# A change to a kernel

A Trainium2 kernel in raw Bass. Each change is traced through the code before it is run; then its result is given, and at the end why.

## The inputs

From the reference program:

~~~python
kernel_name = 'mk_perceiver_d2_seqx_r4_be4b20'
~~~

The reference program's inputs, by name, type and shape:

~~~text
x: float32 [1, 256, 512]
ctx_512: float32 [1, 4096, 128]
L0_xattn_Wq: float32 [512, 512]
L0_xattn_Wkv_expand: float32 [1024, 128]
L0_xattn_Wout: float32 [512, 512]
L0_attn_Wq: float32 [512, 512]
L0_attn_bq: float32 [512]
L0_attn_Wk: float32 [128, 512]
L0_attn_bk: float32 [128]
L0_attn_Wv: float32 [128, 512]
L0_attn_bv: float32 [128]
L0_attn_Wo: float32 [512, 512]
L0_attn_bo: float32 [512]
L0_attn_qn_w: float32 [32]
L0_attn_kn_w: float32 [32]
L0_attn_scale: float32 []
L0_ffn_router_w: float32 [32, 512]
L0_ffn_w_gate: float32 [32, 512, 192]
L0_ffn_w_up: float32 [32, 512, 192]
L0_ffn_w_down: float32 [32, 192, 512]
L1_xattn_Wq: float32 [2048, 512]
L1_xattn_w_kc_q: float32 [16, 128, 384]
L1_xattn_w_kc_kv: float32 [16, 128, 128]
L1_xattn_W_qr: float32 [16, 384, 64]
L1_xattn_W_kr: float32 [16, 128, 64]
L1_xattn_Wo: float32 [512, 2048]
L1_attn_W_in: float32 [512, 2320]
L1_attn_conv_w: float32 [4, 1280]
L1_attn_conv_b: float32 [1280]
L1_attn_dt_bias: float32 [16]
L1_attn_A_log: float32 [16]
L1_attn_D: float32 [16]
L1_attn_norm_scale: float32 [1024]
L1_attn_W_out: float32 [1024, 512]
L1_ffn_w_gate_up: float32 [2816, 512]
L1_ffn_w_down: float32 [512, 1408]
~~~

## The kernel

This version passes the check below. Parts that the changes do not touch are left out, as marked.

~~~python
from contextlib import ExitStack
import concourse.bass as bass
from concourse import mybir
P = 128
D = 512
KT = D // P
T = 256
NT = T // P
CD = 128
L = 4096
NH, HD = 16, 32
KVH = 4
HALF = HD // 2
WINDOW = 64
CAUSAL = 3 * P
KEYS = (slice(0, P), slice(P, 3 * P))
QKV = (NH + 2 * KVH) * HD
LN_EPS, RMS_EPS = 1e-5, 1e-8
NEG = -1e30
NE, TOPK, FI = 32, 8, 192
XH, XK, XQ, XR = 16, 128, 384, 64
QT = XQ // P
LEFT = P // 2
CH = 512
NCH = L // CH
DI, DS, SH, HP, CONV = 1024, 128, 16, 64, 4
XBC = DI + 2 * DS
CT = XBC // P
IT = DI // P
DIN = DI + XBC + SH
FF = 1408
GT, DT, FT = 2 * FF // P, D // P, FF // P
FC = FF // 4
FR = FC // (2 * FF // P)
QMAX, QEPS = 127.0, 1e-8
ROUND = 1.5 * 2 ** 23
RB1, RB2 = 2 * FF // XH, D // XH
BLOCKS = KT * GT + FT * DT
BG = 8
STORES = 16 * (KT + DT + 2)
PAIRS = NE // 2
# ... lines 42 to 44 left out
ALU = mybir.AluOpType
ACT = mybir.ActivationFunctionType
AX = mybir.AxisListType
class Chain:
    def __init__(self, engine, sem):
        self.engine, self.sem, self.n, self.base = engine, sem, 0, 0
    def __call__(self, instruction):
        instruction.then_inc(self.sem, 1)
        self.n += 1
        self.engine.wait_ge(self.sem, self.base + self.n)
class Marks:
    def __init__(self, sem, **counts):
        self.sem, self.before, n = sem, {}, 0
        for name, count in counts.items():
            self.before[name] = n
            n += count
    def at(self, name, k):
        return self.before[name] + k
def perceiver(nc, a, out):
    ctx = ExitStack()
    with ctx:
        def sb(name, shape, dt=F32, at=ctx):
            return at.enter_context(nc.sbuf_tensor(name, shape, dt))
        def sem(name):
            return ctx.enter_context(nc.semaphore(name))
        PS = ctx.enter_context(nc.psum_tensor("PS", [P, 8, 512], F32))
# ... lines 71 to 80 left out
        early = ExitStack()
        kvr = sb("kvr", [P, L // P, CD], F32, early)
        xH = sb("xH", [P, KT, T], F32R, early)
        xL = sb("xL", [P, KT, T], F32R, early)
# ... lines 85 to 89 left out
        CC = 8
        arena = ExitStack()
        A = lambda n, s, d=F32: sb(n, s, d, arena)
# ... lines 93 to 98 left out
        sm = A("sm", [P, 2, 4, CAUSAL]); pr = A("pr", [P, 2, 4, CAUSAL])
        nmx = A("nmx", [P, 2, NT, 4]); sums = A("sums", [P, NT, NH]); rec = A("rec", [P, NT, NH])
        PT = A("PT", [P, 4, 3, P])
# ... lines 102 to 121 left out
        w_rows = nc.dram_tensor("w_rows", [NE, T], F32)
        arena.close()
        arena = ExitStack()
        kvH, kvL = (A(n, [P, L // P, CD], F32R) for n in ("kvH", "kvL"))
        kvTH, kvTL = (A(n, [P, L], F32R) for n in ("kvTH", "kvTL"))
        qp = A("qp", [P, XH, T])
# ... lines 128 to 143 left out
        blocks = nc.dram_tensor("blocks", [P, BLOCKS, P], BF16)
        s_rows = nc.dram_tensor("s_rows", [2 * FF + D], F32)
# ... lines 146 to 160 left out
        after = A("after", [P, P]); upto = A("upto", [P, T]); gm = A("gm", [P, 3 * P])
# ... lines 162 to 180 left out
        q_ps = sem("q_ps"); q_ready = sem("q_ready")
        s_ps = sem("s_ps"); s_masked = sem("s_masked"); max_ready = sem("max_ready"); p_ready = sem("p_ready")
        pT_ps = sem("pT_ps"); pT_even = sem("pT_even"); pT_odd = sem("pT_odd"); o_ps = sem("o_ps")
        on_ready = sem("on_ready"); oT_ps = sem("oT_ps"); oT_ready = sem("oT_ready"); proj_ps = sem("proj_ps")
# ... lines 185 to 192 left out
        wT_ps = sem("wT_ps"); wT_ready = sem("wT_ready"); w_stored = sem("w_stored")
        kvT_ps = sem("kvT_ps"); kvTH_ready = sem("kvTH_ready"); kvTL_ready = sem("kvTL_ready"); kvH_ready = sem("kvH_ready"); kvL_ready = sem("kvL_ready")
        qtab_in = sem("qtab_in")
        wqX_in, kcq_in, wr2_in, wo2_in = ([sem(f"{n}{b}") for b in range(2)] for n in ("wqX_in", "kcq_in", "wr2_in", "wo2_in"))
# ... lines 197 to 221 left out
        def wait(eng, s, value):
            if not (isinstance(value, int) and value <= 0):
                eng.wait_ge(s, value)
        def pairs(eng, step, first=1):
            for i in range(first):
                for b in range(2):
                    step(2 * i + b, i, b)
            with eng.Fori(first, PAIRS // 2 - 1) as i:
                for b in range(2):
                    step(i * 2 + b, i, b)
            for b in range(2):
                step(PAIRS - 2 + b, PAIRS // 2 - 1, b)
        block = ctx.enter_context(nc.Block())
        def ctx_chunk(sp, c):
            rows = slice(c * CC * P, (c + 1) * CC * P)
            sp.dma_start(craw[:, c % 2], a["ctx"][rows].rearrange("(t p) d -> p t d", p=P)).then_inc(ctx_in[c % 2], 16)
            sp.dma_start(ccos[:, c % 2], a["cosK"][rows].rearrange("(t p) d -> p t d", p=P)).then_inc(ctx_in[c % 2], 16)
            sp.dma_start(csin[:, c % 2], a["sinK"][rows].rearrange("(t p) d -> p t d", p=P)).then_inc(ctx_in[c % 2], 16)
        @block.sync
        def _(sp):
# ... lines 242 to 260 left out
            def expert_weights(n, i, b):
                wait(sp, d_ready, n - 1)
                wait(sp, wL_ready, 2 * n - 2)
                sp.dma_start(rawG[:, b], a["wg"][n]).then_inc(raw_in[b], 16)
                sp.dma_start(rawU[:, b], a["wu"][n]).then_inc(raw_in[b], 16)
                sp.dma_start(rawD[:, b], a["wd"][n]).then_inc(raw_in[b], 16)
# ... lines 267 to 272 left out
            def token_weights(n, i, b):
                wait(sp, hw_ready, n - 1)
                for m in range(2):
                    sp.dma_start(wb[:, b, m], w_rows[2 * n + m].partition_broadcast(P)).then_inc(wb_in[b], 16)
                    sp.dma_start(wb[64 * m:64 * m + 64, b, 2], w_rows[2 * n + m].partition_broadcast(64)).then_inc(wb_in[b], 16)
# ... lines 278 to 291 left out
            def load_wq(n, i, b):
                sp.dma_start(wqX[:, b], a["wqX"][n].rearrange("p (k n) -> p k n", k=KT)).then_inc(wqX_in[b], 16)
            def load_kcq(n, i, b):
                sp.dma_start(kcq[:, b], a["kcq"][n]).then_inc(kcq_in[b], 16)
            def load_rank(n, i, b):
                sp.dma_start(wqr[:, b], a["wqr"][n].rearrange("p (k n) -> p k n", k=QT)).then_inc(wr2_in[b], 16)
                sp.dma_start(wkr[:, b], a["wkr"][n]).then_inc(wr2_in[b], 16)
# ... lines 299 to 305 left out
            def head_loads(n, i, b):
                if not (isinstance(n, int) and n + 2 >= XH):
                    sp.wait_ge(p1_done, n + 1)
                    load_wq(n + 2, i + 1, b)
                if not (isinstance(n, int) and (n + 1 >= XH or n == 0)):
                    sp.wait_ge(p2_done, n)
                    load_kcq(n + 1, i + b, 1 - b)
                if not (isinstance(n, int) and n < 2):
                    sp.wait_ge(p4_done, n - 2)
                    load_rank(n - 1, i + b - 1, 1 - b)
# ... lines 316 to 318 left out
            def load_out(n, b):
                sp.dma_start(kcv[:, b], a["kcv"][n]).then_inc(wo2_in[b], 16)
                sp.dma_start(woX[:, b], a["woX"][n]).then_inc(wo2_in[b], 16)
            sp.wait_ge(qp_ready, XH)
            def load_rows(n):
                sp.dma_start(wrow1[:], a["w1"].rearrange("(n p j) d -> n p j d", n=XH, j=2)[n]).then_inc(wrow_in, 16)
                for t in range(DT):
                    sp.dma_start(wrow2[t * (RB2 // DT):(t + 1) * (RB2 // DT)], a["w2"].rearrange("(n r t) d -> n t r d", n=XH, t=DT)[n][t]).then_inc(wrow_in, 16)
            def rows1(n, k):
                return blocks[:, k * GT:(k + 1) * GT].rearrange("(n r) t d -> n r (t d)", n=XH)[n]
            def rows2(n, t):
                return blocks[:, KT * GT:].rearrange("(n r) (m t) d -> n t r m d", n=XH, t=DT)[n][t]
            scales1 = s_rows[0:2 * FF].rearrange("(n p j) -> n p j", n=XH, j=2)
            scales2 = s_rows[2 * FF:].rearrange("(n p j) -> n p j", n=XH, j=1)
            def store_rows(n):
                for k in range(KT):
                    sp.dma_start(rows1(n, k), wint1[:, :, k * P:(k + 1) * P]).then_inc(wint_stored, 16)
                for t in range(DT):
                    sp.dma_start(rows2(n, t), wint2[t * (RB2 // DT):(t + 1) * (RB2 // DT)].rearrange("p (m d) -> p m d", d=P)).then_inc(wint_stored, 16)
                sp.dma_start(scales1[n], wscale[:, 0:2]).then_inc(wint_stored, 16)
                sp.dma_start(scales2[n], wscale[0:RB2, 2:3]).then_inc(wint_stored, 16)
            for b in range(2):
                load_out(b, b)
            load_rows(0)
            sp.wait_ge(kvL_ready, 1)
            sp.dma_start(win[:], a["win"].rearrange("(k p) n -> p k n", p=P)).then_inc(win_in, 16)
            def out_loads(n, i, b):
                last = isinstance(n, int) and n + 1 >= XH
                sp.wait_ge(wint_ready, n + 1)
                if not last:
                    load_rows(n + 1)
                store_rows(n)
                if not (isinstance(n, int) and (n == 0 or last)):
                    sp.wait_ge(oX_ps, n * NT)
                    load_out(n + 1, 1 - b)
# ... lines 354 to 373 left out
        def _(pool):
# ... lines 375 to 380 left out
            def rstd(k):
                pool.wait_ge(ln_var, k + 1)
                pool.tensor_tensor(ln_rs[:], ln_ve[:], mhalf[:], ALU.pow).then_inc(ln_rstd, 1)
# ... lines 384 to 388 left out
            for q in range(NT):
                ins = pool.affine_select(out=maskB[:, KEYS[q]], in_=maskA[:, KEYS[q]], compare_op=ALU.is_ge, fill=NEG, base=WINDOW - q * P,
                                         pattern=[[1, (q + 1) * P]], channel_multiplier=-1)
            ins.then_inc(consts_ready, 1)
            for c in range(L // P // CC):
                b = c % 2
                pool.wait_ge(ctx_in[b], 48 * (c // 2 + 1))
                dst = kvr[:, c * CC:(c + 1) * CC, :]
                def pair(t):
                    return t.rearrange("p t (i two) -> p t i two", two=2)
                def tab(t, lo, hi):
                    return t[:, :, lo:hi].unsqueeze(3).broadcast_to([P, CC, hi - lo, 2])
                pool.tensor_tensor(pair(crot[:, :, 0:64]), pair(craw[:, b, :, 64:128]), tab(csin[:, b], 0, 32), ALU.mult).then_inc(pool_step, 1)
                pool.tensor_tensor(pair(crot[:, :, 64:128]), pair(craw[:, b, :, 0:64]), tab(csin[:, b], 32, 64), ALU.mult).then_inc(pool_step, 1)
                step.n += 2
                step(pool.tensor_tensor(pair(dst), pair(craw[:, b]), tab(ccos[:, b], 0, 64), ALU.mult))
                ins = pool.tensor_tensor(dst, dst, crot[:], ALU.add)
                step(ins)
                pool.sem_inc(ctx_used, 1)
                if c == 1:
                    rstd(1)
            rstd(2)
            def split_down(n, i, b):
                pool.wait_ge(dH_ready, n + 1)
                pool.tensor_tensor(dL[:, b].rearrange("p m n -> p (m n)"), rawD[:, b], dH[:, b].rearrange("p m n -> p (m n)").bitcast(F32),
                                   ALU.subtract).then_inc(d_ready, 1)
            def pool_pair(n, i, b):
                pool.wait_ge(hu_ready, n + 1)
                pool.wait_ge(wb_in[b], (i + 1) * 64)
                wait(pool, hL_ready, n)
                pool.tensor_tensor(hw[:], hu[:], wb[:, b], ALU.mult).then_inc(hw_ready, 1)
                if not (isinstance(n, int) and n == PAIRS - 1):
                    split_down(n + 1, i + b, 1 - b)
            split_down(0, 0, 0)
            pairs(pool, pool_pair)
            rstd(3)
            def round_rows(n, i, b):
                pool.wait_ge(winv_ready, n + 1)
                pool.tensor_tensor(wrow1[:], wrow1[:], winv[:, 0:2].unsqueeze(2).broadcast_to([RB1 // 2, 2, D]), ALU.mult).then_inc(wdiv_ready, 1)
                pool.tensor_scalar(wrow2[:], wrow2[:], winv[0:RB2, 2:3], ROUND, ALU.mult, ALU.add)
                pool.wait_ge(wdiv_ready, n + 1)
                pool.tensor_tensor(wrow1[:], wrow1[:], rounding[0:RB1 // 2].unsqueeze(2).broadcast_to([RB1 // 2, 2, D]), ALU.add).then_inc(wrnd_ready, 1)
                pool.wait_ge(wrnd_ready, n + 1)
                wait(pool, wint_stored, n * STORES)
                pool.tensor_tensor(wint1[:], wrow1[:], rounding[0:RB1 // 2].unsqueeze(2).broadcast_to([RB1 // 2, 2, D]), ALU.subtract)
                pool.tensor_tensor(wint2[:], wrow2[:], rounding[0:RB2, 0:1].broadcast_to([RB2, FF]), ALU.subtract).then_inc(wint_ready, 1)
            step(pool.memset(rounding[:], ROUND))
            pairs(pool, round_rows)
            rstd(4)
            step(pool.memset(after[:], 1.0))
            pool.affine_select(out=after[:], in_=after[:], compare_op=ALU.is_gt, fill=0.0, base=0, pattern=[[-1, P]],
                               channel_multiplier=1).then_inc(ssm_consts, 1)
            step(pool.memset(upto[:], 1.0))
            pool.affine_select(out=upto[:], in_=upto[:], compare_op=ALU.is_ge, fill=0.0, base=0, pattern=[[1, T]],
                               channel_multiplier=-1).then_inc(ssm_consts, 1)
            pool.tensor_copy(identb[:], ident[:]).then_inc(identb_ready, 1)
            step(pool.memset(ones[:], 1.0))
            step(pool.memset(xp[:, :, 0:CONV - 1], 0.0))
            pool.sem_inc(ssm_consts, 1)
            pool.wait_ge(ssm_dve.sem, ssm_dve.at("a", 1))
            pool.wait_ge(ssm_consts, 3)
            avh = av[:].transpose([0, 2, 1])
            def pool_ssm(n, i, b):
                wait(pool, d_ps, n - 1)
                pool.tensor_tensor(ua[:, b, 0:2], after[:].unsqueeze(1).broadcast_to([P, 2, P]),
                                   avh[:, n].unsqueeze(2).broadcast_to([P, NT, P]), ALU.mult)
                pool.tensor_tensor(ua[:, b, 2], ones[:], avh[:, n, 1:2].broadcast_to([P, P]), ALU.mult).then_inc(ua_ready, 1)
# ... lines 456 to 465 left out
                pool.wait_ge(late_act.sem, late_act.at("sgF", n + 1))
                pool.tensor_tensor(hF[:, n // 4, (n % 4) * FC:(n % 4 + 1) * FC].rearrange("p (r t) -> p t r", t=GT),
                                   sgF[:, n % 2].rearrange("p (t r) -> p t r", t=GT), us[:, n % 2].rearrange("p (t r) -> p t r", t=GT),
                                   ALU.mult).then_inc(hF_ready, 1)
        @block.scalar
        def _(act):
            act.wait_ge(kvA_ps, 1)
            act.activation(kTA[:], PS[:, 0:2, :].rearrange("p b (h t) -> p (b h) t", t=T), ACT.Copy).then_inc(kvA_ready, 1)
            act.activation(vA[:], PS[:, 2:4, :], ACT.Copy).then_inc(kvA_ready, 1)
            for k in range(2):
                act.wait_ge(xnT_ps, k + 1)
                act.activation(xnT[:], PS[:, 0:2, :].rearrange("p b (h t) -> p (b h) t", t=T), ACT.Copy).then_inc(xnT_ready, 1)
                if k == 0:
                    act.wait_ge(q_ps, 1)
                    act.activation(qTA[:], PS[:, 4:6, :].rearrange("p b (h t) -> p (b h) t", t=T), ACT.Copy).then_inc(q_ready, 1)
                else:
                    for q in range(NT):
                        act.wait_ge(msq, q + 1)
                        act.activation(ms[:, q], ms[:, q], ACT.Sqrt).then_inc(rms_ready, 1)
                    act.wait_ge(qkT_ps, 1)
                    act.activation(qkT[:, 0:4, :], PS[:, 4:6, :].rearrange("p b (h t) -> p (b h) t", t=T), ACT.Copy).then_inc(qkT_ready, 1)
                    act.activation(qkT[:, 4, :], PS[:, 6, 0:T], ACT.Copy).then_inc(qkT_ready, 1)
                def exps(t):
                    act.wait_ge(max_ready, 4 * k + t + 1)
                    for j in range(4):
                        for q in range(NT):
                            ins = act.activation(pr[:, t % 2, j, KEYS[q]], sm[:, t % 2, j, KEYS[q]], ACT.Exp,
                                                 bias=nmx[:, t % 2, q, j:j + 1], accum_out=sums[:, q, 4 * t + j:4 * t + j + 1])
                    ins.then_inc(p_ready, 1)
                exps(0)
                for t in range(4):
                    for j in (1, 3):
                        act.wait_ge(pT_ps, 16 * k + 4 * t + j + 1)
                        act.activation(PT[:, j], PS[:, 5, 0:3 * P].rearrange("p (b t) -> p b t", t=P), ACT.Copy).then_inc(pT_odd, 1)
                    if t < 3:
                        exps(t + 1)
                act.wait_ge(oT_ps, k + 1)
                act.activation(oT[:], PS[:, 0:2, :].rearrange("p b (h t) -> p (b h) t", t=T), ACT.Copy).then_inc(oT_ready, 1)
            act.wait_ge(xnT_ps, 3)
            src = PS[:, 0:2, :].rearrange("p b (h t) -> p (b h) t", t=T)
            act.activation(xnT[:], src, ACT.Copy).then_inc(xnT_ready, 1)
            act.wait_ge(xnT_ready, 3)
            act.activation(xH[:], xnT[:], ACT.Copy).then_inc(xH_ready, 1)
            def split_gate_up(n, i, b):
                act.wait_ge(raw_in[b], (i + 1) * 48)
                wait(act, gu_done, n - 1)
                act.activation(gH[:, b].rearrange("p k m n -> p (k m n)"), rawG[:, b], ACT.Copy).then_inc(wH_ready, 1)
                act.activation(uH[:, b].rearrange("p k m n -> p (k m n)"), rawU[:, b], ACT.Copy).then_inc(wH_ready, 1)
                wait(act, down_done, n - 1)
                act.activation(dH[:, b].rearrange("p m n -> p (m n)"), rawD[:, b], ACT.Copy).then_inc(dH_ready, 1)
            def act_pair(n, i, b):
                if not (isinstance(n, int) and n == PAIRS - 1):
                    split_gate_up(n + 1, i + b, 1 - b)
                if isinstance(n, int) and n == 0:
                    act.wait_ge(wT_ps, 1)
                    act.activation(wT[:], PS[0:NE, 7, 0:T], ACT.Copy).then_inc(wT_ready, 1)
                act.wait_ge(gu_done, n + 1)
                wait(act, hu_ready, n)
                act.activation(sg[:], PS[:, 3 * b:3 * b + 3, 0:T], ACT.Silu).then_inc(sg_ready, 1)
                act.wait_ge(hw_ready, n + 1)
                wait(act, down_done, n - 1)
                act.activation(hH[:, b], hw[:], ACT.Copy).then_inc(hH_ready, 1)
            split_gate_up(0, 0, 0)
            act.wait_ge(lmax_ready, 1)
            for t in range(NT):
                ins = act.activation(ex[:, t], PS[:, 6, t * NE:(t + 1) * NE], ACT.Exp, bias=lmx[:, t:t + 1])
            ins.then_inc(ex_ready, 1)
            pairs(act, act_pair)
            act.wait_ge(x_done, 3)
            act.activation(kvH[:], kvr[:], ACT.Copy).then_inc(kvH_ready, 1)
            for c in range(NCH):
                act.wait_ge(kvT_ps, c + 1)
                act.activation(kvTH[:, c * CH:(c + 1) * CH], PS[:, c % 4, :], ACT.Copy).then_inc(kvTH_ready, 1)
            act.wait_ge(xnT_ps, 4)
            act.activation(xnT[:], PS[:, 4:6, :].rearrange("p b (h t) -> p (b h) t", t=T), ACT.Copy).then_inc(xnT_ready, 1)
            def act_head(n, i, b):
                if not (isinstance(n, int) and n + 1 >= XH):
                    act.wait_ge(p1_done, n + 2)
                    wait(act, p2_done, n)
                    act.activation(qh[:, 1 - b], PS[:, 1 - b, 0:T], ACT.Copy).then_inc(qh_ready, 1)
                if not (isinstance(n, int) and n < 2):
                    low_rank(n - 2)
            def low_rank(n):
                act.wait_ge(p3_done, n + 1)
                wait(act, p4_done, n)
                act.activation(qr[:], PS[0:XR, 6, 0:T], ACT.Copy).then_inc(qr_ready, 1)
                act.wait_ge(p4_done, n + 1)
                act.activation(qp[:, n], PS[:, 7, 0:T], ACT.Copy).then_inc(qp_ready, 1)
            act.wait_ge(p1_done, 1)
            act.activation(qh[:, 0], PS[:, 0, 0:T], ACT.Copy).then_inc(qh_ready, 1)
            pairs(act, act_head, 2)
            low_rank(XH - 2)
            low_rank(XH - 1)
            def stage_query(n, b):
                act.activation(qsH[:, b], qp[:, n], ACT.Copy).then_inc(qsH_ready, 1)
            def exps_of(n, b, c):
                for q in range(NT):
                    if c == 0:
                        act.wait_ge(nm_ready, n * NT + (q + 1))
                    at = sp_[:, q, c * CH:(c + 1) * CH]
                    act.activation(at, at, ACT.Exp, bias=nmX[:, b, q:q + 1], accum_out=csum[:, b, q, c:c + 1]).then_inc(exp_done, 1)
            def context_out(n, b):
                act.wait_ge(v_done, n * NCH + NCH)
                act.activation(cT[:, b], PS[:, 6, 0:T], ACT.Copy).then_inc(cT_ready, 1)
            def values_out(n, b):
                act.wait_ge(vX_ps, n + 1)
                act.activation(vT[:, b], PS[:, 7, 0:T], ACT.Copy).then_inc(vX_ready, 1)
# ... lines 573 to 617 left out
            def act_ssm(n, i, b):
                act.wait_ge(d_ps, n + 1)
                wait(act, mh_ready, n - 1)
                act.activation(decay[:, b], PS[:, 6 + b, 0:3 * P], ACT.Exp).then_inc(decay_ready, 1)
# ... lines 622 to 626 left out
            for t in range(NT):
                act.wait_ge(late_dve.sem, late_dve.at("y", t + 1))
                ins = act.activation(xdt[:, t], y[:, t], ACT.Square, accum_out=ss[:, t:t + 1])
            ins.then_inc(late_act.sem, 1)
            for m in range(IT):
                act.wait_ge(late_pe.sem, late_pe.at("yT", m // 4 + 1))
# ... lines 633 to 638 left out
            def integers(t):
                act.wait_ge(hr_ready, t + 1)
                act.activation(hq[:, t], hr[:, t], ACT.Copy, bias=-ROUND).then_inc(hq_ready, 1)
# ... lines 642 to 645 left out
                act.activation(sgF[:, n % 2], gs[:, n % 2], ACT.Silu, scale=sx[:, n // 4:n // 4 + 1]).then_inc(late_act.sem, 1)
                if n == 6:
                    integers(0)
            for t in range(NT):
                if t:
                    integers(t)
                act.wait_ge(late_pe.sem, late_pe.at("hqT", t + 1))
                act.activation(hqT[:, :, t * P:(t + 1) * P], PSb[:, 6 - 2 * t:8 - 2 * t, :].rearrange("p b n -> p (b n)")[:, 0:FF].rearrange("p (k t) -> p k t", t=P),
                               ACT.Copy).then_inc(hqT_ready, 1)
        @block.vector
        def _(dve):
            step = Chain(dve, dve_step)
            def layer_norm(k, stats=True):
                if stats:
                    for t in range(NT):
                        ins = dve.bn_stats(ln_st[:, t, :], x[:, t, :])
                    step(ins)
                for t in range(NT):
                    ins = dve.bn_aggr(ln_mv[:, t, :], ln_st[:, t, :])
                step(ins)
                step(dve.tensor_scalar(ln_ve[:], ln_mv[:, :, 1], LN_EPS, None, ALU.add))
                dve.sem_inc(ln_var, 1)
                dve.wait_ge(ln_rstd, k + 1)
                for t in range(NT):
                    dve.tensor_scalar(xn[:, t, :], x[:, t, :], ln_mv[:, t, 0:1], ln_rs[:, t:t + 1],
                                      ALU.subtract, ALU.mult).then_inc(xn_ready, 1)
            def attention(k, scale, mask, head_major):
                def masked(t):
                    for h in range(2):
                        two = slice(2 * h, 2 * h + 2)
                        dve.wait_ge(s_ps, 8 * k + 2 * t + h + 1)
                        ins = dve.scalar_tensor_tensor(sm[:, t % 2, two], PS[:, two, 0:CAUSAL], scale,
                                                       mask[:].unsqueeze(1).broadcast_to([P, 2, CAUSAL]), ALU.mult, ALU.add)
                        ins.then_inc(s_masked, 1)
                    dve.wait_ge(s_masked, 8 * k + 2 * t + 2)
                    for q in range(NT):
                        ins = dve.tensor_reduce(nmx[:, t % 2, q], sm[:, t % 2, :, KEYS[q]], AX.X, ALU.max, negate=True)
                    ins.then_inc(max_ready, 1)
                masked(0)
                masked(1)
                for t in range(4):
                    for j in (0, 2):
                        dve.wait_ge(pT_ps, 16 * k + 4 * t + j + 1)
                        dve.tensor_copy(PT[:, j], PS[:, 4, 0:3 * P].rearrange("p (b t) -> p b t", t=P)).then_inc(pT_even, 1)
                    if t + 2 < 4:
                        masked(t + 2)
                dve.wait_ge(o_ps, k + 1)
                step(dve.reciprocal(rec[:], sums[:]))
                for q in range(NT):
                    r = rec[:, q, :].rearrange("p (t j) -> p t j", t=4)
                    if not head_major:
                        r = r.transpose([0, 2, 1])
                    dve.tensor_tensor(on[:, q, :].rearrange("p (g h d) -> p g h d", g=4, d=HD),
                                      PS[:, 6 + q, :].rearrange("p (g h d) -> p g h d", g=4, d=HD),
                                      r.unsqueeze(3).broadcast_to([P, 4, 4, HD]), ALU.mult).then_inc(on_ready, 1)
                for q in range(NT):
                    dve.wait_ge(proj_ps, NT * k + q + 1)
                    step(dve.tensor_tensor(x[:, q, :], x[:, q, :], PS[:, 2 + q, :], ALU.add))
                    if q == NT - 1:
                        dve.sem_inc(x_done, 1)
                    ins = dve.bn_stats(ln_st[:, q, :], x[:, q, :])
                    ins.then_inc(dve_step, 1)
                    step.n += 1
                dve.wait_ge(dve_step, step.n)
# ... lines 710 to 717 left out
            NQK = NH + KVH
            for q in range(NT):
# ... lines 720 to 739 left out
                step(dve.tensor_tensor(r[3], odd, c, ALU.mult))
                dve.tensor_tensor(deven, r[0], r[1], ALU.subtract).then_inc(dve_step, 1)
                step.n += 1
                step(dve.tensor_tensor(dodd, r[2], r[3], ALU.add))
# ... lines 744 to 746 left out
            dve.wait_ge(xH_ready, 1)
            step(dve.tensor_tensor(xL[:], xnT[:], xH[:].bitcast(F32), ALU.subtract))
            dve.sem_inc(xL_ready, 1)
            def split_gate_up(n, i, b):
                for j, (raw, hi, lo) in enumerate(((rawG, gH, gL), (rawU, uH, uL))):
                    dve.wait_ge(wH_ready, n * 2 + (j + 1))
                    dve.tensor_tensor(lo[:, b].rearrange("p k m n -> p (k m n)"), raw[:, b],
                                      hi[:, b].rearrange("p k m n -> p (k m n)").bitcast(F32), ALU.subtract).then_inc(wL_ready, 1)
            def dve_pair(n, i, b):
                if not (isinstance(n, int) and n == PAIRS - 1):
                    split_gate_up(n + 1, i + b, 1 - b)
                dve.wait_ge(sg_ready, n + 1)
                wait(dve, hw_ready, n)
                dve.tensor_tensor(hu[:], sg[:], PS[:, 3 * b:3 * b + 3, T:2 * T], ALU.mult).then_inc(hu_ready, 1)
                dve.wait_ge(hH_ready, n + 1)
                dve.tensor_tensor(hL[:, b], hw[:], hH[:, b].bitcast(F32), ALU.subtract).then_inc(hL_ready, 1)
            split_gate_up(0, 0, 0)
            dve.wait_ge(logit_ps, 1)
            logits = PS[:, 6, 0:NT * NE].rearrange("p (t e) -> p t e", e=NE)
            step(dve.tensor_reduce(lmx[:], logits, AX.X, ALU.max))
            step(dve.tensor_scalar(lmx[:], lmx[:], -1.0, None, ALU.mult))
            dve.sem_inc(lmax_ready, 1)
            dve.wait_ge(ex_ready, 1)
            for t in range(NT):
                step(dve.max(top[:, t], ex[:, t]))
                step(dve.match_replace(rest[:, t], top[:, t], ex[:, t], 0.0))
            step(dve.tensor_tensor(rest[:], ex[:], rest[:], ALU.subtract))
            step(dve.tensor_reduce(wsum[:], rest[:], AX.X, ALU.add))
            step(dve.reciprocal(wsum[:], wsum[:]))
            step(dve.tensor_tensor(wt[:], rest[:], wsum[:].unsqueeze(2).broadcast_to([P, NT, NE]), ALU.mult))
            dve.sem_inc(wt_ready, 1)
            pairs(dve, dve_pair)
            dve.wait_ge(down_done, PAIRS)
            for t in range(NT):
                step(dve.tensor_tensor(x[:, t, :], x[:, t, :], PS[:, 6 + t, :], ALU.add))
            dve.sem_inc(x_done, 1)
            layer_norm(3)
            for c in range(NCH):
                dve.wait_ge(kvTH_ready, c + 1)
                dve.tensor_tensor(kvTL[:, c * CH:(c + 1) * CH], PS[:, c % 4, :], kvTH[:, c * CH:(c + 1) * CH].bitcast(F32),
                                  ALU.subtract).then_inc(kvTL_ready, 1)
            dve.wait_ge(kvH_ready, 1)
            dve.tensor_tensor(kvL[:], kvr[:], kvH[:].bitcast(F32), ALU.subtract).then_inc(kvL_ready, 1)
            dve.wait_ge(qtab_in, 32)
            def dve_head(n, i, b):
                dve.wait_ge(p2_done, n + 1)
                wait(dve, qb_ready, n)
                big = PS[:, 2 + 2 * b:4 + 2 * b, :].rearrange("p k (h t) -> p (k h) t", t=T)
                dve.tensor_tensor(qm1[:], big[:, 0:QT], cosQ[:], ALU.mult)
                dve.tensor_tensor(qm2[:, 0], big[:, 1], sinQ[:, 0], ALU.mult)
                dve.tensor_tensor(qm2[:, 1], big[:, 0], sinQ[:, 1], ALU.mult)
                dve.tensor_tensor(qm2[0:LEFT, 2], big[LEFT:P, 2], sinQ[LEFT:P, 2], ALU.mult)
                dve.tensor_tensor(qm2[LEFT:P, 2], big[0:LEFT, 2], sinQ[0:LEFT, 2], ALU.mult).then_inc(qm_ready, 1)
                dve.wait_ge(qm_ready, n + 1)
                wait(dve, p3_done, n - 1)
                dve.tensor_tensor(qb[:, b], qm1[:], qm2[:], ALU.add).then_inc(qb_ready, 1)
            pairs(dve, dve_head, 2)
            def stage_query(n, b):
                dve.wait_ge(qsH_ready, n + 1)
                dve.tensor_tensor(qsL[:, b], qp[:, n], qsH[:, b].bitcast(F32), ALU.subtract).then_inc(qsL_ready, 1)
            def scores_out(n, c, b):
                for q in range(NT):
                    dve.wait_ge(sX_ps, n * (NT * NCH) + (NT * c + q + 1))
                    dve.tensor_scalar(sp_[:, q, c * CH:(c + 1) * CH], PS[:, q, :], 1.0, None, ALU.mult, ALU.max,
                                      accum_out=cmax[:, q, c:c + 1]).then_inc(sX_out, 1)
                    if c == NCH - 1:
                        dve.wait_ge(sX_out, n * (NT * NCH) + (NT * c + q + 1))
                        dve.tensor_reduce(nmX[:, b, q:q + 1], cmax[:, q], AX.X, ALU.max, negate=True).then_inc(nm_ready, 1)
            def add_out(n, b, q):
                dve.wait_ge(oX_ps, n * NT + (q + 1))
                dve.wait_ge(rec_ready, n + 1)
                wait(dve, oX_added, n * NT + q)
                dve.scalar_tensor_tensor(x[:, q, :], PS[:, 7, :], recX[:, b, q:q + 1], x[:, q, :], ALU.mult, ALU.add).then_inc(oX_added, 1)
            def dve_scores(n, i, b):
                last = isinstance(n, int) and n + 1 >= XH
                for c in range(NCH):
# ... lines 823 to 825 left out
                    dve.tensor_tensor(pL[:, c % 2], PS[:, 2 + 2 * (c % 2):4 + 2 * (c % 2), :].rearrange("p k (h t) -> p (k h) t", t=T),
                                      pH[:, c % 2].bitcast(F32), ALU.subtract).then_inc(pL_ready, 1)
                    if c == 6 and not (isinstance(n, int) and n == 0):
                        add_out(n - 1, 1 - b, 0)
# ... lines 830 to 862 left out
            def row_scales(scale, inverse, src):
                step(dve.tensor_reduce(scale, src, AX.X, ALU.max, apply_absolute_value=True))
                step(dve.tensor_scalar(scale, scale, 1.0 / QMAX, QEPS, ALU.mult, ALU.max))
                step(dve.reciprocal(inverse, scale))
            def turned_weights(n, b):
                dve.wait_ge(wqT_ps, n + 1)
                dve.tensor_copy(wturned[:, 0:SH * BG * P].rearrange("p (n d) -> p n d", n=SH)[:, n], PSb[:, 4 + b, :]).then_inc(wqT_ready, 1)
# ... lines 870 to 888 left out
            for m in range(0, CT, 2):
                for k in range(1, CONV):
                    for c in (m, m + 1):
                        if k == 1:
                            dve.wait_ge(ssm_act.sem, ssm_act.at("tap", c + 1))
                        ins = dve.scalar_tensor_tensor(cv[:, c], xp[:, c, k:k + T], cw[:, c, k:k + 1], cv[:, c], ALU.mult, ALU.add)
                        if c == m:
                            ins.then_inc(dve_step, 1)
                            step.n += 1
                    step(ins)
                dve.sem_inc(ssm_dve.sem, 2)
            dve.wait_ge(ssm_pe.sem, ssm_pe.at("g", 1))
# ... lines 901 to 907 left out
            def dve_ssm(n, i, b):
                dve.wait_ge(decay_ready, n + 1)
                wait(dve, y_ps, n - 1)
                dve.tensor_tensor(mh[:, b], decay[:, b], gm[:], ALU.mult).then_inc(mh_ready, 1)
                if not (isinstance(n, int) and n < 3):
                    turned_weights(n - 3, 1 - b)
# ... lines 914 to 934 left out
            def rounded(t):
                dve.wait_ge(hF_ready, 4 * (t + 1))
                row_scales(hs[:, t:t + 1], hsi[:, t:t + 1], hF[:, t])
                dve.tensor_scalar(hr[:, t], hF[:, t], hsi[:, t:t + 1], ROUND, ALU.mult, ALU.add).then_inc(hr_ready, 1)
            def scale1(c):
                return swb[:, c * FC:(c + 1) * FC].rearrange("p (r t) -> p t r", t=GT)
# ... lines 941 to 960 left out
        def _(pe):
            def transpose_tiles(src, bank, done):
                for kt in range(KT):
                    for t in range(NT):
                        at = (kt % 2) * T + t * P
                        mm = pe.transpose(PS[:, bank + kt // 2, at:at + P], src[:, t, kt * P:(kt + 1) * P], ident[:])
                mm.then_inc(done, 1)
            def attention(k, q, kk, v, col, wo, wo_in):
                def scores(t):
                    for j in range(4):
                        if t and j % 2 == 0:
                            pe.wait_ge(s_masked, 8 * k + 2 * t + j // 2 - 1)
                        for i in range(NT):
                            mm = pe.matmul(PS[:, j, KEYS[i]], q(t, j)[:, i * P:(i + 1) * P], kk(t, j)[:, 0:(i + 1) * P], start=True, stop=True)
                        if j % 2:
                            mm.then_inc(s_ps, 1)
                def values(t, j):
                    if j % 2 == 0:
                        pe.wait_ge(pT_even, 8 * k + 2 * t + j // 2 + 1)
                    else:
                        pe.wait_ge(pT_odd, 8 * k + 2 * t + j // 2 + 1)
                    c = col(t, j)
                    pe.matmul(PS[:, 6, c:c + HD], PT[:, j, 0], v(t, j, 0), start=True, stop=True)
                    pe.matmul(PS[:, 7, c:c + HD], PT[:, j, 1], v(t, j, 0), start=True, stop=False)
                    mm = pe.matmul(PS[:, 7, c:c + HD], PT[:, j, 2], v(t, j, 1), start=False, stop=True)
                    if t == 3 and j == 3:
                        mm.then_inc(o_ps, 1)
                scores(0)
                scores(1)
                for t in range(4):
                    if t + 2 < 4:
                        scores(t + 2)
                    pe.wait_ge(p_ready, 4 * k + t + 1)
                    for j in range(4):
                        if j >= 2 or t > 0:
                            prev = 8 * k + 2 * t + j // 2
                            pe.wait_ge(pT_odd if j % 2 else pT_even, prev)
                        for b in range(3):
                            mm = pe.transpose(PS[:, 4 + j % 2, b * P:(b + 1) * P], pr[:, t % 2, j, b * P:(b + 1) * P], ident[:])
                        mm.then_inc(pT_ps, 1)
                        if j:
                            values(t, j - 1)
                    values(t, 3)
                for q_ in range(NT):
                    pe.wait_ge(on_ready, NT * k + q_ + 1)
                transpose_tiles(on, 0, oT_ps)
                pe.wait_ge(oT_ready, k + 1)
                pe.wait_ge(wo_in, 16)
                for i in range(NT):
                    for kt in range(KT):
                        mm = pe.matmul(PS[:, 2 + i, :], oT[:, kt, i * P:(i + 1) * P], wo[:, kt, :], start=(kt == 0), stop=(kt == KT - 1))
                    mm.then_inc(proj_ps, 1)
            pe.wait_ge(ctxT_in, 16)
            pe.wait_ge(wkvA_in, 16)
            for m in range(KT):
                pe.matmul(PS[:, m // 2, (m % 2) * T:(m % 2 + 1) * T], wkvA[:, m * P:(m + 1) * P], ctxT[:], start=True, stop=True)
            for i in range(NT):
                mm = pe.matmul(PS[:, 2 + i, :], ctxT[:, i * P:(i + 1) * P], wkvA[:, D:2 * D], start=True, stop=True)
            mm.then_inc(kvA_ps, 1)
            pe.wait_ge(consts_ready, 2)
            pe.wait_ge(xn_ready, NT)
            pe.wait_ge(kvA_ready, 1)
            transpose_tiles(xn, 0, xnT_ps)
# ... lines 1024 to 1062 left out
            def gate_up(n, i, b):
                pe.wait_ge(wL_ready, n * 2 + 2)
                wait(pe, hu_ready, n - 1)
                for m in range(3):
                    for j, (hi, lo) in enumerate(((gH, gL), (uH, uL))):
                        for kt in range(KT):
                            for c, (w, v) in enumerate(((hi, xH), (hi, xL), (lo, xH))):
                                mm = pe.matmul(PS[:, 3 * b + m, j * T:(j + 1) * T], w[:, b, kt, m, :], v[:, kt, :],
                                               start=(kt == 0 and c == 0), stop=(kt == KT - 1 and c == 2))
                mm.then_inc(gu_done, 1)
            def down(n, i, b):
                first, last = (isinstance(n, int) and n == e for e in (0, PAIRS - 1))
                pe.wait_ge(hL_ready, n + 1)
                pe.wait_ge(d_ready, n + 1)
                for t in range(NT):
                    for m in range(3):
                        for c, (h, w) in enumerate(((hH, dH), (hH, dL), (hL, dH))):
                            mm = pe.matmul(PS[:, 6 + t, :], h[:, b, m, t * P:(t + 1) * P], w[:, b, m, :],
                                           start=(first and m == 0 and c == 0), stop=(last and m == 2 and c == 2),
                                           skip_group_check=True)
                mm.then_inc(down_done, 1)
            def pe_pair(n, i, b):
                if not (isinstance(n, int) and n == PAIRS - 1):
                    gate_up(n + 1, i + b, 1 - b)
                down(n, i, b)
# ... lines 1088 to 1094 left out
            for c in range(NCH):
                if c >= 4:
                    pe.wait_ge(kvTL_ready, c - 3)
                for j in range(4):
                    mm = pe.transpose(PS[:, c % 4, j * P:(j + 1) * P], kvr[:, 4 * c + j, :], ident[:])
                mm.then_inc(kvT_ps, 1)
            pe.wait_ge(xn_ready, 4 * NT)
# ... lines 1102 to 1104 left out
            def p1(n, i, b):
                pe.wait_ge(wqX_in[b], (i + 1) * 16)
                wait(pe, qh_ready, n - 1)
                for kt in range(KT):
                    mm = pe.matmul(PS[:, b, 0:T], wqX[:, b, kt, :], xnT[:, kt, :], start=(kt == 0), stop=(kt == KT - 1))
                mm.then_inc(p1_done, 1)
            def p2(n, i, b):
                pe.wait_ge(kcq_in[b], (i + 1) * 16)
                pe.wait_ge(qh_ready, n + 1)
                wait(pe, qm_ready, n - 1)
                for m in range(QT):
                    mm = pe.matmul(PS[:, 2 + 2 * b + m // 2, (m % 2) * T:(m % 2 + 1) * T], kcq[:, b, m * P:(m + 1) * P], qh[:, b, :],
                                   start=True, stop=True)
                mm.then_inc(p2_done, 1)
            def p3(n, i, b):
                pe.wait_ge(wr2_in[b], (i + 1) * 32)
                pe.wait_ge(qb_ready, n + 1)
                wait(pe, qr_ready, n)
                for m in range(QT):
                    mm = pe.matmul(PS[0:XR, 6, 0:T], wqr[:, b, m, :], qb[:, b, m, :], start=(m == 0), stop=(m == QT - 1))
                mm.then_inc(p3_done, 1)
            def p4(n, i, b):
                pe.wait_ge(qr_ready, n + 1)
                wait(pe, qp_ready, n)
                pe.matmul(PS[:, 7, 0:T], wkr[:, b, :], qr[:], start=True, stop=True).then_inc(p4_done, 1)
            def pe_head(n, i, b):
                late = not (isinstance(n, int) and n < 2)
                if not (isinstance(n, int) and n + 1 >= XH):
                    p1(n + 1, i + b, 1 - b)
                if late:
                    p3(n - 2, i - 1, b)
                p2(n, i, b)
                if late:
                    p4(n - 2, i - 1, b)
# ... lines 1139 to 1143 left out
            def scores(n, b, c):
                if c == 0:
                    pe.wait_ge(qsL_ready, n + 1)
                for q in range(NT):
                    wait(pe, sX_out, n * (NT * NCH) + (NT * c + q - 1))
                    for j, (w, v) in enumerate(((qsH, kvTH), (qsH, kvTL), (qsL, kvTH))):
                        mm = pe.matmul(PS[:, q, :], w[:, b, q * P:(q + 1) * P], v[:, c * CH:(c + 1) * CH], start=(j == 0), stop=(j == 2))
                    mm.then_inc(sX_ps, 1)
            def turn(n, c):
                wait(pe, pL_ready, n * NCH + (c - 1))
                for q in range(NT):
                    pe.wait_ge(exp_done, n * (NT * NCH) + (NT * c + q + 1))
                    for j in range(4):
                        at = (j % 2) * T + q * P
                        mm = pe.transpose(PS[:, 2 + 2 * (c % 2) + j // 2, at:at + P], sp_[:, q, (4 * c + j) * P:(4 * c + j + 1) * P], ident[:])
                mm.then_inc(t_done, 1)
            def weigh(n, c):
                pe.wait_ge(pL_ready, n * NCH + (c + 1))
                if c == 0:
                    wait(pe, cT_ready, n)
                for j in range(4):
                    for k, (w, v) in enumerate(((kvH, pH), (kvH, pL), (kvL, pH))):
                        mm = pe.matmul(PS[:, 6, 0:T], w[:, 4 * c + j, :], v[:, c % 2, j, :],
                                       start=(c == 0 and j == 0 and k == 0), stop=(c == NCH - 1 and j == 3 and k == 2))
                mm.then_inc(v_done, 1)
            def values(n, b, loads):
                pe.wait_ge(wo2_in[b], loads * 32)
                pe.wait_ge(cT_ready, n + 1)
                wait(pe, oX_added, n * NT)
                pe.matmul(PS[:, 7, 0:T], kcv[:, b, :], cT[:, b, :], start=True, stop=True).then_inc(vX_ps, 1)
            def head_out(n, b, q):
                if q:
                    pe.wait_ge(oX_added, n * NT + 1)
                else:
                    pe.wait_ge(vX_ready, n + 1)
                pe.matmul(PS[:, 7, :], vT[:, b, q * P:(q + 1) * P], woX[:, b, :], start=True, stop=True).then_inc(oX_ps, 1)
            def pe_scores(n, i, b):
# ... lines 1181 to 1195 left out
                weigh(n, NCH - 1)
            pe.wait_ge(kvL_ready, 1)
            for c in range(NCH):
                scores(0, 0, c)
# ... lines 1200 to 1238 left out
            Y = PS[:, 0:4, :].rearrange("p (l b) (h c) -> p l (b h) c", l=NT, c=HP)
            xdth = xdt[:].rearrange("p t (h c) -> p t h c", c=HP)
            def log_decay(n, i, b):
                pe.wait_ge(ua_ready, n + 1)
                wait(pe, decay_ready, n - 1)
                pe.matmul(PS[:, 6 + b, 0:T], ua[:, b, 0, :], upto[:], start=True, stop=False)
                pe.matmul(PS[:, 6 + b, P:T], ua[:, b, 2, :], upto[:, 0:P], start=False, stop=True)
                pe.matmul(PS[:, 6 + b, T:T + P], ua[:, b, 1, :], upto[:, 0:P], start=True, stop=True).then_inc(d_ps, 1)
            def ssm_out(n, i, b):
                pe.wait_ge(mh_ready, n + 1)
                pe.matmul(Y[:, 0, n, :], mh[:, b, 0:P], xdth[:, 0, n, :], start=True, stop=True)
                pe.matmul(Y[:, 1, n, :], mh[:, b, P:T], xdth[:, 0, n, :], start=True, stop=False)
                pe.matmul(Y[:, 1, n, :], mh[:, b, T:], xdth[:, 1, n, :], start=False, stop=True).then_inc(y_ps, 1)
            def pe_ssm(n, i, b):
                if not (isinstance(n, int) and n == SH - 1):
                    log_decay(n + 1, i + b, 1 - b)
                ssm_out(n, i, b)
                if isinstance(n, int) and n == 2:
                    pe.wait_ge(wblk_in, 64)
                if not (isinstance(n, int) and n < 2):
                    turn_blocks(n - 2, groups[:, n - 2], b, BG)
            groups = wblk[:, 0:SH * BG].rearrange("p (n e) d -> p n e d", n=SH)
            def turn_blocks(n, src, b, count, ready=None):
                wait(pe, wqT_ready, n - 1 if ready is None else ready)
                for m in range(count):
                    mm = pe.transpose(PSb[:, 4 + b, m * P:(m + 1) * P], src[:, m, :], identb[:])
                mm.then_inc(wqT_ps, 1)
# ... lines 1266 to 1302 left out
            def turn_inner(t):
                pe.wait_ge(hq_ready, t + 1)
                for m in range(FT):
                    mm = pe.transpose(PSb[:, 6 - 2 * t + m // 8, (m % 8) * P:(m % 8 + 1) * P], hq[:, t, m * P:(m + 1) * P], identb[:])
                mm.then_inc(late_pe.sem, 1)
            def down_inner(t):
                pe.wait_ge(hqT_ready, t + 1)
                for m in range(FT):
                    mm = pe.matmul(PS[:, t, :], hqT[:, m, t * P:(t + 1) * P], w2T[:, m, :], start=(m == 0), stop=(m == FT - 1))
                mm.then_inc(inner_done, 1)
# ... lines 1313 to 1317 left out
def rope_table(length, dim):
    import numpy as np
    e = np.arange(0, dim, 2, dtype=np.float32) / np.float32(dim)
    inv = (np.float32(1) / (10000.0 ** e.astype(np.float64)).astype(np.float32)).astype(np.float32)
    f = (np.arange(length, dtype=np.float32)[:, None] * inv[None, :]).astype(np.float64)
    return np.cos(f).astype(np.float32), np.sin(f).astype(np.float32)
# ... lines 1324 to 1337 left out
    def up(w):
        w = w.reshape(PAIRS, 2, KT, P, FI).transpose(0, 3, 2, 1, 4)
        left = w[..., P:].reshape(PAIRS, P, KT, 1, P)
        return c(np.concatenate([w[..., :P], left], axis=3).reshape(PAIRS, P, KT * 3 * P))
    def down(w):
        w = w.reshape(PAIRS, 2, FI, D)
        left = w[:, :, P:].reshape(PAIRS, 1, P, D)
        return c(np.concatenate([w[:, :, :P], left], axis=1).transpose(0, 2, 1, 3).reshape(PAIRS, P, 3 * D))
# ... lines 1346 to 1363 left out
def kernel(**inputs):
# ... lines 1365 to 1370 left out
    for name, v in layouts({k: np.asarray(v) for k, v in inputs.items()}).items():
        arrays[f"in_{name}"] = v
        aps[name] = nc.dram_tensor(f"in_{name}", v.shape, mb.dt.from_np(v.dtype), kind="ExternalInput").ap()
    out = nc.dram_tensor("out_0", (1, T, D), F32, kind="ExternalOutput").ap()
# ... lines 1375 to 1378 left out
~~~

## The check

Each version is built for the chip and then run in the instruction-level simulator with its race detector on. The run must end, and the outputs must be finite and agree with the reference within bounds. A version can fail by a data race, a semaphore race, a deadlock, NaN or inf, wrong values, a read of memory that it has not written, or a refusal by the build. The simulator fills memory that was never written with NaN and refuses most reads of bytes that still belong to an earlier tile. The race detector takes semaphore waits and drains, with what follows from them, as order. Queue order serves between TensorE's matmuls and transposes, except in the row-tile case below; on another engine it does not order a compute instruction's write after an earlier compute instruction's read, whatever the distance. It also counts as data races, when nothing orders them, two engines on one PSUM bank and 32-partition quadrant, reads included; two matmuls from different row tiles of one tiling mode into one bank and quadrant; and two Pool instructions in which different Q7 cores both read or both write the same 16 partitions, the cores being counted from each operand's start partition. A wait on an engine's compute instruction covers its earlier compute instructions. Most reads of SBUF or PSUM bytes last written under another tensor's name are refused, padding included.

## Change 1, to the kernel above

~~~diff
--- before.py
+++ after.py
@@ -422,6 +422,8 @@
             split_down(0, 0, 0)
             pairs(pool, pool_pair)
             rstd(3)
+            pool.wait_ge(kvH_ready, 1)
+            pool.tensor_tensor(kvL[:], kvr[:], kvH[:].bitcast(F32), ALU.subtract).then_inc(kvL_ready, 1)
             def round_rows(n, i, b):
                 pool.wait_ge(winv_ready, n + 1)
                 pool.tensor_tensor(wrow1[:], wrow1[:], winv[:, 0:2].unsqueeze(2).broadcast_to([RB1 // 2, 2, D]), ALU.mult).then_inc(wdiv_ready, 1)
@@ -491,7 +493,7 @@
                         for q in range(NT):
                             ins = act.activation(pr[:, t % 2, j, KEYS[q]], sm[:, t % 2, j, KEYS[q]], ACT.Exp,
                                                  bias=nmx[:, t % 2, q, j:j + 1], accum_out=sums[:, q, 4 * t + j:4 * t + j + 1])
-                    ins.then_inc(p_ready, 1)
+                        ins.then_inc(p_ready, 1)
                 exps(0)
                 for t in range(4):
                     for j in (1, 3):
@@ -532,12 +534,12 @@
             ins.then_inc(ex_ready, 1)
             pairs(act, act_pair)
             act.wait_ge(x_done, 3)
-            act.activation(kvH[:], kvr[:], ACT.Copy).then_inc(kvH_ready, 1)
             for c in range(NCH):
                 act.wait_ge(kvT_ps, c + 1)
                 act.activation(kvTH[:, c * CH:(c + 1) * CH], PS[:, c % 4, :], ACT.Copy).then_inc(kvTH_ready, 1)
             act.wait_ge(xnT_ps, 4)
             act.activation(xnT[:], PS[:, 4:6, :].rearrange("p b (h t) -> p (b h) t", t=T), ACT.Copy).then_inc(xnT_ready, 1)
+            act.activation(kvH[:], kvr[:], ACT.Copy).then_inc(kvH_ready, 1)
             def act_head(n, i, b):
                 if not (isinstance(n, int) and n + 1 >= XH):
                     act.wait_ge(p1_done, n + 2)
@@ -785,8 +787,6 @@
                 dve.wait_ge(kvTH_ready, c + 1)
                 dve.tensor_tensor(kvTL[:, c * CH:(c + 1) * CH], PS[:, c % 4, :], kvTH[:, c * CH:(c + 1) * CH].bitcast(F32),
                                   ALU.subtract).then_inc(kvTL_ready, 1)
-            dve.wait_ge(kvH_ready, 1)
-            dve.tensor_tensor(kvL[:], kvr[:], kvH[:].bitcast(F32), ALU.subtract).then_inc(kvL_ready, 1)
             dve.wait_ge(qtab_in, 32)
             def dve_head(n, i, b):
                 dve.wait_ge(p2_done, n + 1)
@@ -990,8 +990,8 @@
                 for t in range(4):
                     if t + 2 < 4:
                         scores(t + 2)
-                    pe.wait_ge(p_ready, 4 * k + t + 1)
                     for j in range(4):
+                        pe.wait_ge(p_ready, 16 * k + 4 * t + j + 1)
                         if j >= 2 or t > 0:
                             prev = 8 * k + 2 * t + j // 2
                             pe.wait_ge(pT_odd if j % 2 else pT_even, prev)
~~~

### Trace

1. The diff, in order.
 - Pool: after `rstd(3)`, a wait on `kvH_ready` and the `kvL` subtract, incrementing `kvL_ready`.
 - ACT `exps`: `ins.then_inc(p_ready, 1)` moves inside the `j` loop, so there are four increments per `t`.
 - ACT: the `kvH` copy moves after the fourth `xnT` copy.
 - DVE: the `kvH_ready` wait and the `kvL` subtract go.
 - PE: the single `p_ready` wait becomes one per `j`, at `16 * k + 4 * t + j + 1`.

2. Counts on `p_ready`. With k=0, t=0, `exps(0)` brings it to 1, 2, 3, 4, and PE waits for 1, 2, 3, 4. With t=2, increments 9 to 12 meet waits 9 to 12. With k=1, t=3, the last wait is 16+12+3+1 = 32, the total. Each increment sits on the q=1 activation, which covers q=0 of the same `j`. The transposes of `pr[:, t % 2, j]` therefore have their producer, and no printed line still uses the old count.

3. Does anything else depend on all four `j` being done at the first transpose? The buffers that `exps(t)` reads are `sm[:, t % 2, j, KEYS[q]]` and `nmx[:, t % 2, q, j:j + 1]`. Both are written again by DVE in `masked(t + 2)`, same parity. That DVE code carries no wait on `p_ready`; its waits must supply the order indirectly.

4. DVE at k=0, t=0. It waits `pT_ps` for 1, copies `PT[:, 0]`, waits `pT_ps` for 3, copies `PT[:, 2]`, then calls `masked(2)`. There h=0 waits `s_ps` for 5 and writes `sm[:, 0, 0:2]`; h=1 waits `s_ps` for 6 and writes `sm[:, 0, 2:4]`. After its own `s_masked` wait it writes all of `nmx[:, 0, q]`.

5. What `pT_ps` at 3 means. It is the increment of the j=2 transposes. Before the change PE had passed `p_ready` at 1, placed on j=3 of `exps(0)`, so every read of `sm[:, 0]` was over. After it, PE at j=2 has passed only `p_ready` at 3, which covers j=0, 1, 2. The j=3 activations, reading `sm[:, 0, 3]` with bias `nmx[:, 0, q, 3:4]`, may still be running.

6. Could `s_ps` at 6 close it? It comes from `scores(2)`, which PE issues at the top of its t=0 trip, before any `p_ready` wait of that trip. Its own waits are on `s_masked` at 3 and 4, which are DVE increments from `masked(1)`. Neither follows `exps(0)` at j=3. PE's j=2 wait on `pT_even` at 1 is also a DVE increment. `values(0, 0)` and `values(0, 1)` wait on `pT_even` and `pT_odd` at 1; the `pT_odd` copy is issued on ACT after `exps(0)`, but `values(0, 1)` stands after the j=2 transposes on PE, so `pT_ps` at 3 does not include it.

7. So ACT's read of `sm[:, 0, 3]` and DVE's write of `sm[:, 0, 2:4]` have no chain between them. The same holds for `nmx[:, 0, q]`, column 3. At t=1 the pair repeats: DVE waits `pT_ps` for 7, which rests on `p_ready` at 7, while j=3 carries 8, and `masked(3)` overwrites parity 1. For t=2 and 3 no `masked` follows. The second `attention` repeats it with k=1.

8. `pr` and `sums`. `exps(2)` overwrites `pr[:, 0]` after ACT's wait on `pT_ps` at 8, beyond every transpose of t=0. `sums` is read by DVE after `o_ps`, which follows the last transposes and so `p_ready` at 16. Both are covered.

9. The `kvL` move. Pool's `rstd(3)` feeds `layer_norm(3)`, whose `xn` feeds the fourth transposes, ACT's `xnT` copy, then `kvH`. Pool waits on `kvH_ready` only after `rstd(3)`, so no cycle forms. The operands are SBUF, legal for Pool, and their shapes match. PE and the SP load of `win` still wait on `kvL_ready`, as before, and that increment arrives without needing either. Removing the DVE wait leaves no printed `kvL` use unguarded. Where `early` closes is left out, so other overlays of `kvr` cannot be judged.

10. Weighing: the `kvL` move holds in the printed lines, and the finer `p_ready` counts balance. The loss is the implied order from j=3 of `exps(t)` to `masked(t + 2)`. It lies in the first attention, before the `kvL` work, and is missing on every schedule. The forecast is a data race on `sm` (and `nmx`) between ACT's read and DVE's write.

Verdict before the run: it fails with a data race (chance of passing: 4 in 100).

### Result

The version failed with a data race.

~~~text
RaceCondition: Single-core race (core 0)
WRITE(sm) without proper synchronization with prior op READ(sm) which is Activation instruction #11, but this WRITE is only synchronized with Activation instructions through #10.
Prior Instruction I-891 : ACT Activation out=[dt.float32@pr_set+1152:[[3072, 128], [1, 128]], dt.float32@sums_set+3:[[32, 128], [1, 1]]] in=[dt.float32@sm_set+1152:[[3072, 128], [1, 128]], dt.float32@nmx_set+3:[[16, 128], [1, 1]], 1, 0] func=ActivationFunctionType.Exp 
Current Instruction I-1772 : DVE TensorScalarPtr wait:S[s_ps]>=6 out=[dt.float32@sm_set+768:[[3072, 128], [1, 768]]] in=[dt.float32@PS_set+1024:[[4096, 128], [512, 2], [1, 384]], 0.1767766952966369, dt.float32@maskA_set:[[384, 128], [0, 2], [1, 384]]] op0=AluOpType.mult reverse0=False op1=AluOpType.add reverse1=False apply_transpose=False is_tensor_scalar_addr=False is_scalar_tensor_tensor=True is_tensor_tensor_scan=False negate_second_output=False  update:S[s_masked]++1
~~~

## Trying a fix

Step 7 found it. ACT instruction #11 is I-891, exps(0) at j=3, reading `sm` at 1152; I-1772 is `masked(2)`, h=1, writing columns 768 to 1535. DVE must wait for all four `p_ready` increments of exps(t - 2), for k and parity alike; this also guards `nmx`.

~~~diff
--- before.py
+++ after.py
@@ -674,4 +674,6 @@
             def attention(k, scale, mask, head_major):
                 def masked(t):
+                    if t >= 2:
+                        dve.wait_ge(p_ready, 16 * k + 4 * (t - 2) + 4)
                     for h in range(2):
                         two = slice(2 * h, 2 * h + 2)
~~~

The wait asks for 16k+4 before `masked(2)` and 16k+8 before `masked(3)`, the j=3 increments of `exps(0)` and `exps(1)`, so every read of `sm` and `nmx` precedes the overwrite. Those exps need only `masked(0)` and `masked(1)` and earlier copies, so no cycle forms. The remaining risk is the moved `kvL` subtract: left-out lines may reuse the space of `kvr` while Pool still reads it. A pass is likely. Chance of passing: 85 in 100.

The patched version passed the check.

The run confirms that the wait on `p_ready` closes the race and that the moved `kvL` subtract passes with it; the patched version was not run on a chip. The patch cures the fault and keeps the change. It orders slightly more than needed: the h=0 write of `sm` also waits for j=3, though `pT_ps` already covers j=0 and 1. The forecast's worry about the space of `kvr` was a guess at left-out lines.

## Why change 1 failed

The rule is the check's own: a DVE write must be ordered after another engine's earlier read of the same bytes by semaphore waits or drains and what follows from them. `masked` had no wait on `p_ready` before the change either. One increment after j=3, awaited by PE before the first transpose, made every `pT_ps` of that t imply that all `sm` reads of `exps(t)` were over.

On a chip the hazard is real: the Trainium skill (the big-picture page) says engines run independently and unsynchronised access to the same memory is a hazard. Whether timing hides it is not run.

The trace in hindsight. The forecast of a data race was right, by the right cause. Steps 4 to 7 decided it, and step 6 matters most, since it ruled out `s_ps` and the `s_masked` waits as a closing line.

The `nmx` race and the t=1 pair follow from the code but are not named by the message; the repair's wait covers both. Step 9 left the closing of `early` unseen; the patched version, which keeps the `kvL` move, passed, which settles it for the check.

To carry over. When one completion count is split into finer ones, list every buffer whose later read or overwrite relied on the coarse count, directly or through another engine's semaphore, here `sm` and `nmx` through `pT_ps`, and recount what that chain still proves.
